# A change to a kernel

A Trainium2 kernel in raw Bass. Each change is traced through the code before it is run; then its result is given, and at the end why.

## The inputs

From the reference program:

~~~python
kernel_name = 'mk_lm_tower_d1_tok_ids512_r4_37d9fa'
~~~

The reference program's inputs, by name, type and shape:

~~~text
x: int32 [8, 1024]
L0_tok_emb_2: float32 [25000, 128]
L0_tok_emb_3: float32 [25000, 128]
L0_tok_emb_4: float32 [25000, 128]
L0_tok_proj_w: float32 [128, 384]
L0_tok_proj_b: float32 [128]
L0_attn_dw: float32 [128, 128, 3]
L0_attn_db: float32 [128]
L0_attn_wq_cr: float32 [128, 128]
L0_attn_bq_cr: float32 [128]
L0_attn_wk_cr: float32 [128, 128]
L0_attn_bk_cr: float32 [128]
L0_attn_wv_cr: float32 [128, 128]
L0_attn_bv_cr: float32 [128]
L0_attn_ln_cr_g: float32 [128]
L0_attn_ln_cr_b: float32 [128]
L0_attn_wq_d: float32 [128, 128]
L0_attn_bq_d: float32 [128]
L0_attn_wk_d: float32 [128, 128]
L0_attn_bk_d: float32 [128]
L0_attn_wv_d: float32 [128, 128]
L0_attn_bv_d: float32 [128]
L0_attn_ln_d_g: float32 [128]
L0_attn_ln_d_b: float32 [128]
L0_attn_wq_c: float32 [128, 128]
L0_attn_bq_c: float32 [128]
L0_attn_wk_c: float32 [128, 128]
L0_attn_bk_c: float32 [128]
L0_attn_wv_c: float32 [128, 128]
L0_attn_bv_c: float32 [128]
L0_attn_ln_c_g: float32 [128]
L0_attn_ln_c_b: float32 [128]
L0_attn_temp: float32 []
L0_attn_gw: float32 [3, 384]
L0_attn_gb: float32 [3]
L0_ffn_W_router: float32 [128, 32]
L0_ffn_b_router: float32 [32]
L0_ffn_W_up: float32 [8, 128, 341]
L0_ffn_b_up: float32 [8, 341]
L0_ffn_W_down: float32 [32, 341, 128]
L0_ffn_b_down: float32 [32, 128]
~~~

## The kernel

This version passes the check below. Parts that the changes do not touch are left out, as marked.

~~~python
from contextlib import ExitStack
import concourse.bass as bass
from concourse import mybir
ALU = mybir.AluOpType
ACT = mybir.ActivationFunctionType
AX_X = mybir.AxisListType.X
F32 = mybir.dt.float32
F32R = mybir.dt.float32r
BF16 = mybir.dt.bfloat16
I32 = mybir.dt.int32
F16 = mybir.dt.float16
B, S, C = 8, 1024, 128
P = 128
NT = S // P
TOK = B * S
TT = TOK // P
# ... lines 17 to 19 left out
NE, GROUP = 32, 4
# ... lines 21 to 24 left out
TOPK = TOK // NE
HALVES = TOPK // P
# ... lines 27 to 34 left out
EH = NE // SHARES
CHUNKS = P // EH
SPLIT = 576
# ... lines 38 to 41 left out
for _name, _width in (("conv", 3 * C), ("k_d", C), ("qk_c", 2 * C), ("v_d", VW), ("v_c", VW), ("k_cr", C), ("v_cr", VW)):
    WCOL[_name] = (_at, _at + _width)
    _at += _width
WSPLIT = _at
for _name, _width in (("v_nat", 3 * C), ("q_cr", C), ("q_d", C), ("proj", 3 * C), ("router", NE)):
    WCOL[_name] = (_at, _at + _width)
    _at += _width
WALL = _at
COL = dict(db=0, bq_cr=1, bk_cr=2, bq_d=3, bk_d=4, ln_g=5, ln_b=8, bv=11, gw=14)
NCOL = 23
ROW, _at = {}, 0
for _name, _width in (("proj_b", C), ("bqk_c", 2 * C), ("bv", 3 * C), ("ln_g", 3 * C), ("ln_b", 3 * C),
                      ("b_router", NE), ("gb", 3), ("temp", 1)):
    ROW[_name] = (_at, _at + _width)
    _at += _width
NROW = _at
CON, _at = {}, 0
for _name, _width in (("ident", P), ("same", P), ("upto", P), ("after", P), ("pair", P), ("pair_below", P),
                      ("below", P), ("slot", TOPK),
                      ("slotcol", HALVES), ("slotmid", HALVES)):
    CON[_name] = (_at, _at + _width)
    _at += _width
NCON = _at
NEAR = 2 * P
WHO = dict(gram="av", xT="av", qk_raw="v", down="av", k_d="av", k_cr="av", q_c="av", k_c="av",
           v_cr="v", v_dc="v", x2T="a", route="v", probT="a")
AHEAD_OF_LOOP = """gram0 gram1 gram2 gram3 gram4 gram5 xT0 k_d0 gram6 gram7 v_dc0 gram8 qk_raw0 qk_raw1 v_dc1 v_dc2 v_dc3
    xT1 qk_raw2 qk_raw3 k_d1 down0 k_cr0 v_cr0 v_cr1"""
FIRST = ("v_dc4 v_dc5 | v_dc6 v_dc7", "k_c0 k_c1 | q_c0", "gram0+ | ", "| gram1+", "| gram2+", "q_c1 | gram3+",
         "| gram4+", "gram5+ |", "gram6+ |", "| gram7+", "xT0+ | gram8+", "k_d0+ | qk_raw0+", "qk_raw1+ | v_dc0+",
         "| gram0++", "xT1+ |", "k_d1+ | qk_raw2+", "down0+ | qk_raw3+", "k_cr0+ | gram1++", "| v_cr0+",
         "v_cr1+ | v_dc1+", "k_c0+ | gram2++", "k_c1+ | v_dc2+ v_dc3+", "x2T0 q_c0+ | v_dc4+ gram3++",
         "route0 | v_dc5+ gram4++")
SECOND = ("v_dc6 | v_dc7", "| gram5+", "| q_c1", "xT0+ |", "gram6+ | v_dc0+", "k_d0+ | v_dc1+",
          "gram7+ | v_dc2+", "qk_raw0+ | v_dc3+", "| gram8+", "x2T1- | qk_raw1+", "| route1-", "| gram0++", "xT1+ |",
          "k_d1+ | qk_raw2+", "down0+ | qk_raw3+", "k_cr0+ | gram1++", "| v_cr0+", "| gram2++",
          "k_c0+ | v_cr1+", "k_c1+ | v_dc4+", "q_c0+ | gram3++", "gram4++ | v_dc5+", "x2T0 | v_dc6+", "gram5++ v_dc7+ | route0")
STEADY = ("| xT0+", "q_c1 | ", "k_d0+ | v_dc0+", "gram6+ | v_dc1+", "qk_raw0+ | v_dc2+", "gram7+ | v_dc3+",
          "qk_raw1+ |", "gram8+ |", "|", "x2T1- |", "xT1+ | route1-", "k_d1+ | qk_raw2+", "down0+ | qk_raw3+",
# ... lines 81 to 87 stand in the diff
N = B * UNITS
TAIL = 14
ITEMS = [named(word, 0) for word in AHEAD_OF_LOOP.split()]
PRE = len(ITEMS)
BANK = [k % 4 for k in range(PRE)]
PLACED = {}
for _b in range(B + 1):
    for _i, _line in enumerate(DRAIN if _b == B else LAST if _b == B - 1 else FIRST if _b == 0 else SECOND if _b == 1 else STEADY):
        for _where, _part in enumerate(_line.split("|")):
            _kept = [n for n in (named(word, _b) for word in _part.split()) if 0 <= n[1] < B]
            PLACED[_b * UNITS + _i, _where] = range(len(ITEMS), len(ITEMS) + len(_kept))
            ITEMS += _kept
AT = {item: k for k, item in enumerate(ITEMS)}
SLOT_OF = {ITEMS[k]: s for (s, _), ks in PLACED.items() for k in ks}
A_COUNT, V_COUNT = [0], [0]
for _name, _s, _j in ITEMS:
    A_COUNT.append(A_COUNT[-1] + ("a" in WHO[_name] and (_name, _j) != ("gram", NT)))
    V_COUNT.append(V_COUNT[-1] + ("v" in WHO[_name] and (_name, _j) != ("gram", 0)))
def a_done(*item):
    return A_COUNT[AT[item] + 1]
def v_done(*item):
    return V_COUNT[AT[item] + 1]
def routed(s, j):
    return range(*((0, 4), (4, 7 if s == B - 1 else 8), (7, 8))[j])
def items_at(s):
    return (*PLACED.get((s, 0), ()), *PLACED.get((s, 1), ()))
PARTS = NT * (2 * BR - 1)
def part(i, half=None):
    t, br = i // BR, i % BR
    return t * (2 * BR - 1) + max(2 * br - 1, 0) + ((1 if br else 0) if half is None else half) + 1
UNIT_LONG = 4.9
USED_AT = dict(first=1.5, half0=2.2, half1=2.6, second=4.8)
HELD = dict(item=2.7, half=1.7)
BEFORE, TURNED_ON, _last, _free = {}, {}, {BANK[k]: k for k in range(PRE)}, [0.0, 0.0, 0.0]
for k in range(4, PRE):
    BEFORE[k] = k - 4
for _s in range(N + TAIL):
    _turns = [(_s - 1, half) for half in range(2 if (_s - 1) % BR else 1)] if 0 <= _s - 1 < N else []
    _users = [(k, "first") for k in PLACED.get((_s, 0), ())] + [(_turn, f"half{_turn[1]}") for _turn in _turns]
# ... lines 127 to 136 left out
def build_program(nc, x_tok, emb, weights, cols, rows, consts, cand_bits, w_up, b_up, w_down, out):
    table = nc.dram_tensor("token_table", (TOK, XW), F32, kind="Internal").ap()
    with ExitStack() as ctx:
        def sb(name, shape, dt=F32):
            return ctx.enter_context(nc.sbuf_tensor(name, shape, dt))
        def sem(name):
            return ctx.enter_context(nc.semaphore(name))
        attn = ExitStack()
        def asb(name, shape, dt=F32):
            return attn.enter_context(nc.sbuf_tensor(name, shape, dt))
        scores = ctx.enter_context(nc.psum_tensor("scores", [P, 4 * 512], F32))
        turned = ctx.enter_context(nc.psum_tensor("turned", [P, 2 * 512], F32))
        mixed = ctx.enter_context(nc.psum_tensor("mixed", [P, 2 * 512], F32))
# ... lines 150 to 156 left out
        probT = v12_0[:].rearrange("p t i c -> p (t i c)")[:, 0:SHARES * TT // CHUNKS * P]
# ... lines 158 to 283 left out
        u_ok = sem("u_ok")
        z_g = sem("z_g")
        h1_ok = sem("h1_ok")
        st2_ok = sem("st2_ok")
        mv2_ok = sem("mv2_ok")
        ve2_ok = sem("ve2_ok")
        pow2_ok = sem("pow2_ok")
        rstd2_ok = sem("rstd2_ok")
        x2_ok = sem("x2_ok")
        route_v = sem("route_v")
        route_e = sem("route_e")
        prob_ok = sem("prob_ok")
        h1_stored = [sem(f"h1_stored{j}") for j in range(2)]
        row_stored = [sem(f"row_stored{j}") for j in range(2)]
        def W(name, a=0, n=None):
            lo, hi = WCOL[name]
            return w[:, lo + a:(lo + a + n if n else hi)]
        def split(name, a=0, n=None):
            lo, hi = WCOL[name]
            hi = lo + a + n if n else hi
            return w_hi[:, lo + a:hi], w_lo[:, lo + a:hi]
        def R(name):
            return row[:, ROW[name][0]:ROW[name][1]]
        ident = con[:, 0:P]
        def xP_half(x, half):
            return x[:].rearrange("p (w c) -> p w c", w=2)[:, :, half * 256:(half + 1) * 256]
        def by_parity(x):
            return x.rearrange("p (i w) -> p w i", w=2)
        def gramT_of(t):
            return gramT[:, 0 if t == 0 else 3 if t == NT - 1 else 1 + t % 2]
        def bank(k):
            return scores[:, (k % 4) * 512:(k % 4 + 1) * 512]
        def shared_bank(j):
            return (turned[:, 512:1024], mixed[:, 512:1024], turned[:, 0:512], mixed[:, 0:512])[j]
        folded = bank(0)[:, C:4 * C]
        col_means = bank(3)[:, C:C + 2]
        qk_means = bank(1)[:, C:3 * C]
        v_means = bank(2)[:, C:C + 2 * VW]
        def item_bank(k):
# ... lines 323 to 329 stand in the diff
            xf = x_tok.rearrange("b (t p) -> (b t) p", p=P)
            sp.wait_ge(setup_g, 1)
            sp.dma_start(xwi[:, 2:P + 2], xf).then_inc(tok_loaded, 16)
            sp.dma_start(xwi[1:TT, 0:2], xf[0:TT - 1, P - 2:P]).then_inc(tok_loaded, 16)
            sp.dma_start(xwi[0:TT - 1, P + 2:P + 3], xf[1:TT, 0:1], allow_slow_non_contiguous=True).then_inc(tok_loaded, 16)
            sp.dma_start(con[:], consts[:, 0:NEAR]).then_inc(con_in, 16)
            sp.dma_start(row[:], rows).then_inc(loaded, 16)
            sp.dma_start(col[:], cols).then_inc(loaded, 16)
            sp.dma_start(w[:], weights).then_inc(loaded, 16)
            sp.dma_start(bits_i[:], cand_bits[0]).then_inc(bits_in, 16)
            sp.dma_start(bits_x[:], cand_bits[1]).then_inc(bits_in, 16)
            for b in range(B):
                for half in range(2):
                    t = b * NT + half * 4
                    sp.wait_ge(h1_ok, t + 4)
                    sp.dma_start(tokens_out[:, t:t + 4, :], h1[:, half * 4:half * 4 + 4, :]).then_inc(h1_stored[half], 16)
                    sp.wait_ge(prob_ok, b * 2 + half + (1 if t + 4 < TT else 2))
                    sp.dma_start(table_out[:, t:t + 4, :], trow[:, half * 4:half * 4 + 4, :]).then_inc(row_stored[half], 16)
        @block.tensor
        def _(pe):
            def product(dst, lhs, rhs, first_one=True, last_one=True):
                pe.matmul(dst, lhs[0], rhs[0], start=first_one, stop=False)
                pe.matmul(dst, lhs[0], rhs[1], start=False, stop=False)
                return pe.matmul(dst, lhs[1], rhs[0], start=False, stop=last_one)
            def setup():
                pe.wait_ge(con_in, 16)
                for g in range(3):
                    pe.wait_ge(ids_ready, g + 1)
                    pe.transpose(shared_bank(g)[:, 0:TT], hashed[:, g, (1 if g < 2 else 0):(1 if g < 2 else 0) + P],
                                 ident[0:TT, 0:TT]).then_inc(ids_turned, 1)
                pe.wait_ge(loaded, 48)
                pe.wait_ge(setup_g, 7)
                pe.wait_ge(setup_v, 3)
                pe.matmul(bank(0)[:, 0:9], mean_w[:], gate_w[:], start=True, stop=True).then_inc(setup_t, 1)
                pe.wait_ge(setup_v, 7)
                for i in range(BR):
                    pe.matmul(bank(1)[:, 3 * i:3 * i + 3], W("v_nat", i * C, C), gate_w[:, 3 * i:3 * i + 3],
                              start=True, stop=True)
                for i in range(BR):
# ... lines 369 to 375 left out
                for i, name in enumerate(("cr", "d")):
# ... lines 377 to 402 left out
            def gram_item(s, j, dst):
# ... lines 404 to 408 left out
                if j < NT:
                    pe.wait_ge(gathered[j % 4], (s * (NT // 4) + j // 4 + 1) * (3 * 16))
                    for g in range(3):
                        last = pe.transpose(dst[:, g * P:(g + 1) * P], gram[:, j % 4, g, :], ident)
                return last
            def xT_item(s, half, dst):
                pe.wait_ge(x_ready, s * NT + half * 4 + 4)
                for j in range(4):
                    last = pe.transpose(dst[:, j * P:(j + 1) * P], xn[:, half * 4 + j, :], ident)
# ... lines 418 to 424 left out
            def down_item(s, dst):
                pe.wait_ge(xP_a, s * 2 + 2)
                pe.wait_ge(xP_v, s * 2 + 2)
                for tap, at in enumerate((XODD - 1, 0, XODD)):
# ... lines 429 to 448 left out
            def cos_item(which, s, half, dst):
                pe.wait_ge(qk_ready, s * 2 + half + 1)
                for j in range(4):
                    last = pe.transpose(dst[:, j * P:(j + 1) * P], qk_raw[:, half * 4 + j, which * C:(which + 1) * C], ident)
                return last
            def x2T_item(s, j, dst):
                pe.wait_ge(x2_ok, s * NT + routed(s, j)[-1] + 1)
                for i, t in enumerate(routed(s, j)):
                    last = pe.transpose(dst[:, i * P:(i + 1) * P], trow[:, t, 0:C], ident)
                return last
            def route_item(s, j, dst):
                pe.wait_ge(item_a, a_done("x2T", s, j))
                for i, t in enumerate(routed(s, j)):
# ... lines 462 to 464 left out
            def probT_item(j, dst):
                blocks = range(j * 2, min(j * 2 + 2, TT // CHUNKS - 1))
                pe.wait_ge(route_v, (blocks[-1] + 1) * 10)
                for h in range(SHARES):
                    for i, u in enumerate(blocks):
                        at = (h * len(blocks) + i) * P
                        last = pe.transpose(dst[:, at:at + P],
                                            prob[:, h, u * CHUNKS:(u + 1) * CHUNKS, :].rearrange("p c e -> p (c e)"), ident)
# ... lines 473 to 519 left out
            def turn(n, half):
# ... lines 521 to 524 left out
                for j in range(4):
                    last = pe.transpose(dst[:, j * P:(j + 1) * P], probs[:, n % 2, half * 512 + j * P:half * 512 + (j + 1) * P], ident)
# ... lines 527 to 570 left out
        @block.vector
        def _(dve):
            def setup():
# ... lines 574 to 578 left out
                for i in range(BR):
                    step(dve.tensor_scalar(gate_w[:, 3 * i:3 * i + 3], col[:, COL["gw"] + 3 * i:COL["gw"] + 3 * i + 3],
                                           col[:, COL["ln_g"] + i:COL["ln_g"] + i + 1], None, ALU.mult))
# ... lines 582 to 592 left out
                for i, name in enumerate(("q_cr", "q_d")):
# ... lines 594 to 599 left out
                for i, name in enumerate(("q_cr", "q_d")):
                    last = dve.tensor_scalar(W(name), W(name), float(C), q_shift[:, i:i + 1], ALU.mult, ALU.add)
# ... lines 602 to 606 left out
                for i, name in enumerate(("v_cr", "v_d", "v_c")):
# ... lines 608 to 612 left out
                step(dve.tensor_scalar(v_mean[:], v_mean[:], 1.0 / C, None, ALU.mult))
                dve.wait_ge(setup_v, 13)
                for i, name in enumerate(("v_cr", "v_d", "v_c")):
# ... lines 616 to 619 left out
                for i, name in enumerate(("v_cr", "v_d", "v_c")):
# ... lines 621 to 627 left out
                for i, name in enumerate(("k_cr", "k_d")):
                    dve.tensor_scalar(W(name), folded[:, i * C:(i + 1) * C], SCALE / C, None, ALU.mult)
                step(dve.tensor_scalar(col[:, COL["bk_cr"]:COL["bk_d"] + 1:2], folded[:, 2 * C:2 * C + 2], SCALE / C, None, ALU.mult))
# ... lines 631 to 634 left out
            def without_means():
                dve.wait_ge(setup_t, 4)
                for at, mean in ((col[:, COL["db"]:COL["db"] + 1], col_means[:, 0:1]),
                                 (col[:, COL["bk_d"]:COL["bk_d"] + 1], col_means[:, 1:2]),
                                 (R("bqk_c"), qk_means), (bias_row[:, VW:3 * VW], v_means)):
                    last = dve.scalar_tensor_tensor(out=at, in0=mean, scalar=-float(C), in1=at, op0=ALU.mult, op1=ALU.add)
                last.then_inc(weights_ready, 1)
            def hashes():
# ... lines 643 to 649 left out
                def modulo(v, quot, quot_i):
                    step(dve.tensor_scalar(quot, v, 1.0 / VOCAB, None, ALU.mult))
                    step(dve.tensor_copy(quot_i, quot))
                    step(dve.tensor_copy(quot, quot_i))
                    step(dve.scalar_tensor_tensor(out=v, in0=quot, scalar=-float(VOCAB), in1=v,
                                                  op0=ALU.mult, op1=ALU.add))
                    step(dve.tensor_scalar(quot, v, 0.0, float(VOCAB), ALU.is_lt, ALU.mult))
                    step(dve.tensor_tensor(v, v, quot, ALU.add))
                    step(dve.tensor_scalar(quot, v, float(VOCAB), -float(VOCAB), ALU.is_ge, ALU.mult))
                    step(dve.tensor_tensor(v, v, quot, ALU.add))
                def longer(g, size):
                    step(dve.scalar_tensor_tensor(out=hashed[:, g, 0:size], in0=(hashed[:, g - 1, 0:size] if g else xw[:, 0:size]),
                                                  scalar=64.0, in1=xw[:, g + 1:g + 1 + size], op0=ALU.mult, op1=ALU.add))
# ... lines 663 to 665 left out
                for g, size in enumerate((P + 1, P + 1, P)):
# ... lines 667 to 698 left out
            def cos_scale(s):
# ... lines 700 to 702 left out
                dve.tensor_scalar(inv_norm[:, 0:2 * NT:2], inv_norm[:, 0:2 * NT:2], inv_temp[:, 0:1], None,
                                  ALU.mult).then_inc(norm_v, 1)
                dve.wait_ge(norm_v, s * 2 + 2)
                for half in range(2):
                    part_qk = qk_raw[:, half * 4:half * 4 + 4, :].rearrange("p t (w c) -> p (t w) c", c=C)
                    dve.tensor_tensor(part_qk, part_qk, inv_norm[:, half * 8:half * 8 + 8].unsqueeze(2).to_broadcast([P, 8, C]),
                                      ALU.mult).then_inc(qk_ready, 1)
# ... lines 710 to 721 left out
            def route_probs(s, j):
# ... lines 723 to 729 left out
                dve.tensor_tensor(prob[:, :, s * NT + t0:s * NT + t0 + m, :].rearrange("p h t e -> p t h e"),
                                  r_exp[:, 0:m, :].rearrange("p t (h e) -> p t h e", e=EH),
                                  r_inv[:, 0:m].unsqueeze(2).unsqueeze(3).to_broadcast([P, m, SHARES, EH]), ALU.mult).then_inc(route_v, 1)
                dve.tensor_tensor(trow[:, t0:t0 + m, C:XW], r_exp[:, 0:m, :], inverse, ALU.mult).then_inc(prob_ok, 1)
# ... lines 734 to 768 left out
            def output(n):
# ... lines 770 to 772 left out
                dve.tensor_tensor(o[:, t % 4, br, 0:C + 3], mixed[:, 0:C + 3], gain[:, br, 0:C + 3], ALU.mult).then_inc(o_ok, 1)
# ... lines 774 to 780 left out
            def tile_gate_logits(n):
                m = n % 2
                dve.wait_ge(rstd_ok, n + 1)
                dve.tensor_tensor(logit9[:, m, :, 0:BR], o[:, n % 4, :, C:C + 3].rearrange("p i g -> p g i"),
                                  rstd[:, m, :].unsqueeze(1).to_broadcast([P, 3, BR]), ALU.mult).then_inc(logit_c, 1)
# ... lines 786 to 789 left out
            def tile_gate(n):
# ... lines 791 to 794 left out
                dve.scalar_tensor_tensor(out=gate_r[:, m, :], in0=gate_e[:, m, :], scalar=gate_inv[:, m:m + 1],
                                         in1=rstd[:, m, :], op0=ALU.mult, op1=ALU.mult).then_inc(gate_r_ok, 1)
                dve.tensor_scalar(gate[:, m, :], gate_e[:, m, :], gate_inv[:, m:m + 1], None, ALU.mult).then_inc(scale_ok, 1)
# ... lines 798 to 801 left out
                for br in range(BR):
                    if br:
                        dve.wait_ge(u_part, n * (BR - 1) + br)
                    last = dve.scalar_tensor_tensor(out=u[:, m, br, :], in0=o[:, n % 4, br, 0:C], scalar=gate_r[:, m, br:br + 1],
                                                    in1=u[:, m, br - 1, :] if br else h[:, (b % 2) * NT + t, :],
                                                    op0=ALU.mult, op1=ALU.add)
# ... lines 808 to 848 left out
        @block.scalar
        def _(act):
            def high(k, dst, src, bias=0.0):
                act.wait_ge(item_full, k + 1)
                act.activation(dst, src, ACT.Identity, bias=bias).then_inc(item_a, 1)
            def gram_copy(k, t):
                act.wait_ge(item_full, k + 1)
                src, dst = item_bank(k)[:, 0:3 * P].rearrange("p (g t) -> p g t", t=P), gramT_of(t)
                for g0, g1, at in (((0, 2, slice(1, P)), (2, 3, slice(2, P))) if t == 0 else
                                   ((0, 1, slice(0, P)), (1, 3, slice(0, P - 1))) if t == NT - 1 else
                                   ((0, 3, slice(0, P)),)):
                    last = act.activation(dst[:, g0:g1, at], src[:, g0:g1, at], ACT.Identity)
# ... lines 861 to 868 left out
            def evict(k):
# ... lines 870 to 873 left out
                elif name == "xT":
# ... lines 875 to 878 left out
                    act.activation(xP_half(xP_hi, j), by_parity(xT_hi[s % 2][:, at]), ACT.Identity).then_inc(xP_a, 1)
# ... lines 880 to 887 left out
                elif name == "x2T":
                    tiles = routed(s, j)
                    act.wait_ge(item_full, k + 1)
                    act.activation(x2T[:, tiles[0] % 4 * P:(tiles[-1] % 4 + 1) * P], item_bank(k)[:, 0:len(tiles) * P],
                                   ACT.Identity).then_inc(item_a, 1)
                elif name == "probT":
                    m = min(2, TT // CHUNKS - 1 - j * 2) * P
                    act.wait_ge(item_full, k + 1)
                    act.wait_ge(pv_done, (B - 1) * UNITS)
                    act.activation(probT.rearrange("p (h c) -> p h c", h=SHARES)[:, :, j * 2 * P:j * 2 * P + m],
                                   item_bank(k)[:, 0:SHARES * m].rearrange("p (h c) -> p h c", h=SHARES),
                                   ACT.Identity).then_inc(item_a, 1)
# ... lines 900 to 918 left out
            def keep_turned(n, half):
# ... lines 920 to 923 left out
                act.activation(pT[:, n % 2, half * 512:half * 512 + 512], shared_bank(TURNED_ON[n, half]), ACT.Identity).then_inc(pT_ok, 1)
            def normalise(s, half):
                act.wait_ge(ln1_rstd, s * 2 + half + 1)
                for t in range(half * 4, half * 4 + 4):
                    act.activation(xn[:, t, :], h[:, (s % 2) * NT + t, :], ACT.Identity, bias=shift1[:, t:t + 1],
                                   scale=rstd1[:, t:t + 1]).then_inc(x_ready, 1)
            def tile_x2(n):
# ... lines 931 to 934 left out
                act.activation(trow[:, t, 0:C], h1[:, t, :], ACT.Identity, bias=shift2[:, m:m + 1],
                               scale=rstd2[:, m:m + 1]).then_inc(x2_ok, 1)
            act.wait_ge(setup_g, 4)
            act.activation(warm_up[:], m_half[:, 0:1], ACT.Identity)
# ... lines 939 to 977 left out
        @block.gpsimd
        def _(pool):
# ... lines 980 to 990 left out
            def token_rstd(s, half):
# ... lines 992 to 995 left out
                pool.tensor_scalar(move, mv1[:, half * 4:half * 4 + 4, 0], -1.0, None, ALU.mult)
# ... lines 997 to 1000 left out
                pool.tensor_tensor(move, move, part, ALU.mult).then_inc(ln1_rstd, 1)
# ... lines 1002 to 1007 left out
            def tile_rstd(n):
# ... lines 1009 to 1011 left out
                pool.tensor_tensor(sum_sq[:, m, :], s, s, ALU.mult).then_inc(rstd_g, 1)
                pool.wait_ge(rstd_g, n * 3 + 1)
                pool.nop(nofuse=True)
                pool.tensor_scalar(var_eps[:, m, :], sum_sq[:, m, :], LN_EPS, None, ALU.mult).then_inc(rstd_g, 1)
# ... lines 1016 to 1020 left out
            def tile_sum(n):
                m, t, b = n % 2, n % NT, n // NT
                pool.wait_ge(scale_ok, n + 1)
                pool.tensor_tensor(zb[:, m, :, :], R("ln_b").rearrange("p (i c) -> p i c", c=C),
                                   gate[:, m, :].unsqueeze(2).to_broadcast([P, BR, C]), ALU.mult).then_inc(z_g, 1)
# ... lines 1026 to 1033 left out
            def tile_rstd2(n):
# ... lines 1035 to 1038 left out
                pool.tensor_scalar(shift2[:, m:m + 1], mv2[:, m, 0:1], -1.0, None, ALU.mult)
# ... lines 1040 to 1043 left out
                pool.tensor_tensor(shift2[:, m:m + 1], shift2[:, m:m + 1], rstd2[:, m:m + 1], ALU.mult).then_inc(rstd2_ok, 1)
# ... lines 1045 to 1086 left out
        first_part.__exit__(None, None, None)
        attn.close()
        experts(nc, ctx, consts, con, prob, probT, (bits_i, bits_x, bits_in), (*h1_stored, *row_stored), scores, turned, mixed, table,
                w_up, b_up, w_down, out)
def experts(nc, ctx, consts, con, prob, probT, bits, stored, scores, turned, mixed, table, w_up, b_up, w_down, out):
    CT = TT // CHUNKS
# ... lines 1093 to 1096 left out
    OUT_OF_REACH = 2.0 * TOK
    def sb(name, shape, dt=F32):
        return ctx.enter_context(nc.sbuf_tensor(name, shape, dt))
    def sem(name):
        return ctx.enter_context(nc.semaphore(name))
    far = sb("far", [P, NCON - NEAR])
    far_in = sem("far_in")
    def K(name):
        lo, hi = CON[name]
        return con[:, lo:hi] if hi <= NEAR else far[:, lo - NEAR:hi - NEAR]
    ident = K("ident")
    less_one = sb("less_one", [P, P], F16)
    less_two = sb("less_two", [P, P], F16)
    fours = sb("fours", [NE + 1, P], F16)
    limits = sb("limits", [NE + 1, 2], F16)
    bits_i, bits_x, bits_in = bits
    odd = sb("odd", [P, SHARES, CT * P - SPLIT])
    below = sb("below", [P, CT * P], BF16)
    below_a = sb("below_a", [P, CT * P - SPLIT], BF16)
# ... lines 1116 to 1122 left out
    upto_bf = sb("upto_bf", [P, P], BF16)
    after_bf = sb("after_bf", [P, P], BF16)
    below_bf = sb("below_bf", [P, P], BF16)
    slot_bf = sb("slot_bf", [P, TOPK], BF16)
# ... lines 1127 to 1129 left out
    far_down = sb("far_down", [P, P], BF16)
    pair_bf = sb("pair_bf", [P, P], BF16)
    pair_below_bf = sb("pair_below_bf", [P, P], BF16)
# ... lines 1133 to 1135 left out
    before = sb("before", [TT, NE])
    reached = sb("reached", [TT, NE, TOPK], BF16)
# ... lines 1138 to 1149 left out
    xT = sb("xT", [P, 2, TOPK])
    hid = sb("hid", [FP, 2, FC, TOPK])
    yw = sb("yw", [P, EB, HALVES, C])
    less_ok = sem("less_ok")
    limits_set = sem("limits_set")
    prob_turned = sem("prob_turned")
    prob_copied = sem("prob_copied")
    made = sem("made")
# ... lines 1158 to 1187 left out
    x_in = [sem(f"x_in{j}") for j in range(XB)]
    xt_t = sem("xt_t")
    xt_v = sem("xt_v")
    up_t = sem("up_t")
    hid_a = sem("hid_a")
    down_t = sem("down_t")
    y_v = sem("y_v")
    added = sem("added")
    ones_set = sem("ones_set")
    rows_out = out.rearrange("b s c -> (b s) c")
    def lap(e, buffers):
        return (e // buffers + 1) * 16
    rank_bank, down_bank = mixed[:, 512:1024], mixed[:, 0:512]
    up_bank = scores[:, 1024:2048]
    TRIPLES = [range(0, 1)] + [range(e, min(e + 3, NE)) for e in range(1, NE, 3)]
    FIRST_TRIPLES = 3
    TRIPLE_AT = {0: 3, 3: 4, 6: 5, 11: 6, 14: 7, 16: 8, 18: 9, 21: 10, 24: 11}
    PLACE_BANK = (2, 3, 0, 1, 0)
    IN_LOOP = {1: 2, 10: 3, 13: 4}
    ROUNDS = 3
    UNREAD_TO = 14
    def rounds_of(e):
        return range(min(e * ROUNDS, BITS), min((e + 1) * ROUNDS, BITS))
    def total_at(h):
        return (turned[:, 0:1], turned[:, 400:401])[h]
    def thr_at(h):
        return (turned[:, 512:512 + EH], turned[:, 404:404 + EH])[h]
    def place_bank(g):
        return scores[:, PLACE_BANK[g] * 512:PLACE_BANK[g] * 512 + (GROUP_AT[g + 1] - GROUP_AT[g]) * TT]
    def group_of(e):
        return sum(e >= at for at in GROUP_AT[1:])
    def pairs(g):
        return range(GROUP_AT[g] // PAIR, GROUP_AT[g + 1] // PAIR)
    def pair_columns(mask, j):
        return mask[:, j * PAIR:(j + 1) * PAIR, :].rearrange("p e t -> p (e t)")
    def group_columns(mask, g):
        return mask[:, GROUP_AT[g]:GROUP_AT[g + 1], :].rearrange("p e t -> p (e t)")
    def row_bank(half):
        return turned[:, half * 512:(half + 1) * 512]
# ... lines 1227 to 1233 stand in the diff
        sp.dma_start(bup[:], b_up.rearrange("p g c -> p (g c)")).then_inc(bup_in, 16)
        def load_up(g):
            if g >= 2:
                sp.wait_ge(up_t, (g - 1) * GROUP)
            sp.dma_start(wu[:, g % 2, :], w_up[g, :, :]).then_inc(wu_in[g % 2], 16)
        def load_down(e):
            if e >= EB:
                sp.wait_ge(down_t, e - EB + 1)
            sp.dma_start(wd[:, e % EB, :, :], w_down[e, :, :].rearrange("(c p) h -> p c h", p=FP)).then_inc(wd_in[e % EB], 16)
        for e in range(NE):
            if e % GROUP == 0:
                load_up(e // GROUP)
            load_down(e)
    @block.tensor
    def _(pe):
        for h in range(SHARES):
            last = pe.transpose(scores[:, h * P:(h + 1) * P],
                                prob[:, h, (CT - 1) * CHUNKS:CT * CHUNKS, :].rearrange("p c e -> p (c e)"), ident)
        last.then_inc(prob_turned, 1)
        pe.wait_ge(less_ok, 2)
        pe.wait_ge(limits_set, 2)
        def total(h, k):
            pe.wait_ge(cand_ok[h], k + 1)
            if h > 0:
                pe.wait_ge(counted[h], k + 1)
            pe.matmul(total_at(h), fours[:], limits[:, 0:1], start=True, stop=False)
            pe.wait_ge(counted_a[h], k + 1)
            pe.matmul(total_at(h), less_one[:], count_a[:, h:h + 1], start=False, stop=False)
            pe.wait_ge(counted[h], k + 1)
            pe.matmul(total_at(h), less_two[:], count[:, h:h + 1], start=False, stop=True).then_inc(totalled[h], 1)
        def unread(n, bank):
            for _ in range(n):
                pe.matmul(scores[:, bank * 512:bank * 512 + TOPK], ones_bf[:], slot_bf[:], start=True, stop=True)
        def total_last(h):
            pe.wait_ge(cand_ok[h], BITS)
            pe.wait_ge(counted[h], BITS)
            pe.matmul(total_at(h), fours[:], limits[:, 1:2], start=True, stop=False)
            pe.matmul(total_at(h), less_one[:], count[:, h:h + 1], start=False, stop=True).then_inc(totalled[h], 1)
        def thresholds(h):
            pe.wait_ge(cand_ok[h], BITS + 1)
            pe.transpose(thr_at(h), cand[0:EH, h:h + 1].bitcast(F32).to_broadcast([EH, P]), ident[0:EH, 0:EH]
# ... lines 1275 to 1289 left out
        pe.wait_ge(made, 7)
# ... lines 1291 to 1306 left out
        def places_within(g):
# ... lines 1308 to 1310 left out
            pe.matmul(place_bank(g), far_down[:], group_columns(over, g), start=True, stop=False)
            pe.matmul(place_bank(g), upto_bf[:], group_columns(tie, g), start=False, stop=False)
        def places_before(g):
            pe.wait_ge(sums_a, g + 1)
            for i, j in enumerate(pairs(g)):
                at = place_bank(g)[:, i * P:(i + 1) * P]
                pe.matmul(at, tile_sums[:, 0, j:j + 1].to_broadcast([P, P]), pair_bf[:], start=False, stop=False)
                last = pe.matmul(at, tile_sums[:, 1, j:j + 1].to_broadcast([P, P]), pair_below_bf[:], start=False,
                                 stop=(j == pairs(g)[-1]))
            last.then_inc(place_t, 1)
        def rank(g):
# ... lines 1322 to 1324 left out
            for i, e in enumerate(TRIPLES[g]):
                dst = rank_bank[0:TT, i * P:(i + 1) * P]
                pe.matmul(dst, chosen[:, e, 1:TT + 1], upto_bf[:], start=True, stop=False)
                last = pe.matmul(dst, chosen[:, e, 0:TT], after_bf[:], start=False, stop=True)
            last.then_inc(rank_t, 1)
        def rows_before(g):
            e0, e1 = TRIPLES[g][0], TRIPLES[g][-1] + 1
            pe.wait_ge(rank_a, g + 1)
            pe.matmul(rank_bank[0:TT, 3 * P:3 * P + e1 - e0], below_bf[0:TT, 0:TT], ranks[:, e0:e1, P - 1],
                      start=True, stop=True).then_inc(before_t, 1)
        def rows(g):
            pe.wait_ge(reached_ok, TRIPLES[g][-1] + 1)
            for half in range(HALVES):
                if g >= 1:
                    pe.wait_ge((row_v, row_a)[half], g)
                for i, e in enumerate(TRIPLES[g]):
# ... lines 1341 to 1343 left out
        def turn(e):
# ... lines 1345 to 1349 left out
            for half in range(HALVES):
                last = pe.transpose(scores[:, (e % 2) * 512 + half * P:(e % 2) * 512 + (half + 1) * P],
                                    xg[:, e % XB, half, 0:C], ident)
            last.then_inc(xt_t, 1)
        def up(e):
# ... lines 1355 to 1362 left out
            for c in range(FC):
                n = FP if c < FC - 1 else FP - 1
                last = pe.matmul(up_bank[0:n, c * TOPK:(c + 1) * TOPK], wu[:, g % 2, c * FP:c * FP + n],
# ... lines 1366 to 1394 left out
        places_within(1)
        places_before(1)
        pe.wait_ge(ones_set, 2)
        unread(4, 1)
        rank(2)
        unread(2, 1)
        rows_before(2)
        turn(0)
        unread(2, 1)
        rows(2)
        up(0)
        turn(1)
        for e in range(NE):
            down(e)
            totals(rounds_of(e)[0:1])
            if e in TRIPLE_AT:
                rank(TRIPLE_AT[e])
            if e + 1 < NE:
                up(e + 1)
            if e in TRIPLE_AT:
                rows_before(TRIPLE_AT[e])
            totals(rounds_of(e)[1:2])
            if e + 2 < NE:
                turn(e + 2)
            if e in IN_LOOP:
                sums(IN_LOOP[e])
            if e in TRIPLE_AT:
                if rounds_of(e):
                    pe.wait_ge(cand_ok[1], rounds_of(e)[1] + 2)
                rows(TRIPLE_AT[e])
            if e in IN_LOOP:
                places_within(IN_LOOP[e])
                places_before(IN_LOOP[e])
            elif e < UNREAD_TO:
                unread(8 if e in TRIPLE_AT else 4, (e + 1) % 2)
            totals(rounds_of(e)[2:])
    @block.vector
    def _(dve):
        DONE, HC = (CT - 1) * P, CT * P
        for h in range(SHARES):
# ... lines 1435 to 1445 stand in the diff
        dve.wait_ge(bits_in, 32)
        def count_bit(h, k, tokens):
            dve.wait_ge(cand_ok[h], k + 1)
            dve.tensor_scalar(below[:, 0:tokens], probT[:, h * HC:h * HC + tokens], cand[:, h:h + 1].bitcast(F32), None,
                              ALU.is_lt, ALU.add, accum_out=count[:, h:h + 1]).then_inc(counted[h], 1)
        def settle_bit(h, k):
            dve.tensor_tensor(if_kept[:], cand[:, h:h + 1], bits_i[:, bass.ds(k + 1, 1)], ALU.bitwise_or).then_inc(both_ok[h], 1)
            dve.tensor_tensor(if_dropped[:], cand[:, h:h + 1], bits_x[:, bass.ds(k, 1)], ALU.bitwise_xor).then_inc(both_ok[h], 1)
            dve.wait_ge(both_ok[h], k * 2 + 2)
            dve.wait_ge(totalled[h], k + 1)
            dve.scalar_tensor_tensor(out=cand[:, h:h + 1].bitcast(F32), in0=total_at(h), scalar=if_dropped[:].bitcast(F32),
                                     in1=if_kept[:].bitcast(F32), op0=ALU.max, op1=ALU.min).then_inc(cand_ok[h], 1)
        def keep_thresholds(h):
            dve.wait_ge(thr_t, h + 1)
            dve.tensor_copy(thr[:, h * EH:(h + 1) * EH], thr_at(h)).then_inc(thr_v, 1)
        def later_count(ks):
            for k in ks:
                count_bit(1, k, SPLIT if k < BITS - 1 else HC)
        def later_settle(ks):
            for k in ks:
                settle_bit(1, k)
                if k == BITS - 1:
                    keep_thresholds(1)
        with dve.Fori(0, (BITS - 1) // STEP) as g:
            for j in range(STEP):
                count_bit(0, g * STEP + j, SPLIT)
                settle_bit(0, g * STEP + j)
        for k in range((BITS - 1) // STEP * STEP, BITS - 1):
            count_bit(0, k, SPLIT)
            settle_bit(0, k)
        dve.wait_ge(prob_copied, 1)
        count_bit(0, BITS - 1, HC)
        settle_bit(0, BITS - 1)
        keep_thresholds(0)
        def compare(mask, g, op):
            e0, e1 = GROUP_AT[g], GROUP_AT[g + 1]
            h = e0 // EH
            dve.wait_ge(thr_v, h + 1)
            return dve.tensor_tensor(mask[:, e0:e1, :], prob[:, h, :, e0 - h * EH:e1 - h * EH].rearrange("p t e -> p e t"),
                                     thr[:, e0:e1].unsqueeze(2).to_broadcast([P, e1 - e0, TT]), op)
# ... lines 1486 to 1493 left out
        def choose(g):
# ... lines 1495 to 1499 left out
            dve.scalar_tensor_tensor(out=chosen[:, e0:e1, 1:TT + 1], in0=place_bank(g).rearrange("p (e t) -> p e t", t=TT),
                                     scalar=float(TOPK), in1=reach_bf[:, e0:e1, :], op0=ALU.is_le, op1=ALU.mult
# ... lines 1502 to 1507 left out
        def reach(g):
# ... lines 1509 to 1512 left out
            for e in TRIPLES[g]:
                dve.tensor_scalar(reached[:, e, :], slot_bf[0:TT, :], before[:, e:e + 1], None,
                                  ALU.is_gt).then_inc(reached_ok, 1)
        dve.wait_ge(far_in, 16)
        def find_rows(g):
            e0, e1, m = TRIPLES[g][0], TRIPLES[g][-1] + 1, len(TRIPLES[g])
            dve.wait_ge(row_t, HALVES * g + 1)
            for i, e in enumerate(TRIPLES[g]):
                k = e * HALVES
                dve.tensor_scalar(less[:, k, :], row_bank(0)[:, i * RW:i * RW + P],
                                  K("slotcol")[:, 0:1], None, ALU.is_lt, ALU.add, accum_out=n_less[:, k:k + 1])
# ... lines 1524 to 1529 left out
            dve.tensor_scalar(second, second, 0.5, P / 2.0, ALU.mult, ALU.add)
            at = slice(e0 * HALVES, e1 * HALVES)
            dve.tensor_scalar(slot_f[:, at], tile_no[:, at], float(P), -float(P), ALU.mult, ALU.add).then_inc(slots_v, 1)
# ... lines 1533 to 1540 left out
        def copy_x(e):
# ... lines 1542 to 1544 left out
            dve.tensor_copy(xT[:, e % 2, :], scores[:, (e % 2) * 512:(e % 2) * 512 + TOPK]).then_inc(xt_v, 1)
        def weigh(e):
# ... lines 1547 to 1549 left out
            for half in range(HALVES):
                last = dve.tensor_scalar(yw[:, e % EB, half, :],
                                         down_bank[:, half * C:(half + 1) * C],
                                         xg[:, e % XB, half, C + e:C + e + 1], None, ALU.mult)
# ... lines 1554 to 1559 left out
        dve.tensor_scalar(odd[:, 1, :].bitcast(I32), probT[:, HC + SPLIT:2 * HC].bitcast(I32), 1, None, ALU.bitwise_or
                          ).then_inc(odd_later, 1)
        for e in range(NE):
            first, second, third = (rounds_of(e)[j:j + 1] for j in range(ROUNDS))
            later_count(first)
            weigh(e)
            later_settle(first)
            later_count(second)
            if e in TRIPLE_AT:
                reach(TRIPLE_AT[e])
            later_settle(second)
            if e + 2 < NE:
                copy_x(e + 2)
            if e in TRIPLE_AT:
                find_rows(TRIPLE_AT[e])
            later_count(third)
            if e in IN_LOOP:
                choose(IN_LOOP[e])
            later_settle(third)
            if e > 0 and e + 1 in IN_LOOP:
                find_over(IN_LOOP[e + 1])
                find_ties(IN_LOOP[e + 1])
    @block.scalar
    def _(act):
        act.activation(less_one[:], K("same"), ACT.Identity, scale=-4.0).then_inc(less_ok, 1)
        act.activation(less_two[:], K("same"), ACT.Identity, scale=-8.0).then_inc(less_ok, 1)
        act.wait_ge(odd_ok, 2)
        act.activation(probT.rearrange("p (h c) -> p h c", h=SHARES)[:, :, (CT - 1) * P:],
                       scores[:, 0:SHARES * P].rearrange("p (h c) -> p h c", h=SHARES), ACT.Identity).then_inc(prob_copied, 1)
        def count_bit(h, k):
            act.wait_ge(cand_ok[h], k + 1)
            act.activation(below_a[:], odd[:, h, :], ACT.Sign, bias=cand[:, h:h + 1].bitcast(F32), scale=-1.0,
                           accum_out=count_a[:, h:h + 1]).then_inc(counted_a[h], 1)
        def later_count(ks):
            for k in ks:
                if k < BITS - 1:
                    count_bit(1, k)
        with act.Fori(0, BITS - 1) as k:
            count_bit(0, k)
# ... lines 1599 to 1611 stand in the diff
            at = slice(pairs(g)[0], pairs(g)[-1] + 1)
            act.activation(tile_sums[:, :, at], down_bank[:, 0:2 * NE // PAIR].rearrange("t (m j) -> t m j", m=2)[:, :, at],
                           ACT.Identity).then_inc(sums_a, 1)
        def keep_ranks(g):
            e0, e1 = TRIPLES[g][0], TRIPLES[g][-1] + 1
            act.wait_ge(rank_t, g + 1)
            act.activation(ranks[:, e0:e1, 0:P], rank_bank[0:TT, 0:(e1 - e0) * P].rearrange("p (e t) -> p e t", t=P),
                           ACT.Identity).then_inc(rank_a, 1)
        def find_rows(g):
            e0, e1, m = TRIPLES[g][0], TRIPLES[g][-1] + 1, len(TRIPLES[g])
            act.wait_ge(row_t, HALVES * g + 2)
            for i, e in enumerate(TRIPLES[g]):
                k = e * HALVES + 1
                act.activation(less[:, k, :], row_bank(1)[:, i * RW:i * RW + P], ACT.Sign,
                               bias=K("slotmid")[:, 1:2], scale=-1.0, accum_out=n_less[:, k:k + 1])
            at = slice(e0 * HALVES + 1, (e1 - 1) * HALVES + 2, HALVES)
            act.activation(tile_no[:, at], row_bank(1)[:, 0:m * RW].rearrange("p (i r) -> p i r", r=RW)[:, :, P],
                           ACT.Identity).then_inc(row_a, 1)
        def silu(e):
            act.wait_ge(up_t, e + 1)
            if e >= 2:
                act.wait_ge(down_t, e - 1)
            for c in range(FC):
                n = FP if c < FC - 1 else FP - 1
                k = e // GROUP * FC + c
                last = act.activation(hid[0:n, e % 2, c, :], up_bank[0:n, c * TOPK:(c + 1) * TOPK], ACT.Silu,
                                      bias=bup[0:n, k:k + 1])
            last.then_inc(hid_a, 1)
        keep_sums(0)
        keep_ranks(0)
        find_rows(0)
        keep_ranks(1)
        keep_sums(1)
        find_rows(1)
        keep_ranks(2)
        find_rows(2)
        act.wait_ge(ones_set, 2)
        silu(0)
        act.wait_ge(odd_later, 1)
        for e in range(NE):
            later_count(rounds_of(e)[0:1])
            if e in TRIPLE_AT:
                keep_ranks(TRIPLE_AT[e])
            later_count(rounds_of(e)[1:2])
            if e + 1 < NE:
                silu(e + 1)
            if e in IN_LOOP:
                keep_sums(IN_LOOP[e])
            if e in TRIPLE_AT:
                find_rows(TRIPLE_AT[e])
# ... lines 1662 to 1667 stand in the diff
        pool.memset(ranks[:, :, P + 1:RW], 0.0).then_inc(made_g, 1)
# ... lines 1669 to 1674 stand in the diff
            if e >= XB:
                pool.wait_ge(y_v, e - XB + 1)
            for half in range(HALVES):
                k = e * HALVES + half
                pool.indirect_dma_start(xg[:, e % XB, half, :], None, table,
                                        bass.IndirectOffsetOnAxis(ap=slots[:, k:k + 1], axis=0)).then_inc(x_in[e % XB], 16)
        def scatter(e):
            if e >= 1:
                pool.wait_ge(added, e * 32)
            pool.wait_ge(y_v, e + 1)
            for half in range(HALVES):
                k = e * HALVES + half
                pool.indirect_dma_start(rows_out, bass.IndirectOffsetOnAxis(ap=slots[:, k:k + 1], axis=0),
                                        yw[:, e % EB, half, :], None, compute_op=ALU.add).then_inc(added, 16)
        for kept in stored:
            pool.wait_ge(kept, 16 * B)
        for e in range(AHEAD):
            gather(e)
        for e in range(NE):
            if e + AHEAD < NE:
                gather(e + AHEAD)
            scatter(e)
        pool.wait_ge(added, NE * 32)
def kernel(**inputs):
    import numpy as np
    import concourse.bacc as bacc
    from concourse.bass_utils import run_bass_kernel_spmd
    g = {k: np.ascontiguousarray(v) for k, v in inputs.items()}
    def a(name):
        return g["L0_attn_" + name]
    zero3 = np.zeros((C, VW - C), np.float32)
    parts = [a("dw").transpose(1, 2, 0).reshape(C, 3 * C), a("wk_d"), a("wq_c").T, a("wk_c").T, a("wv_d").T, zero3,
             a("wv_c").T, zero3, a("wk_cr"), a("wv_cr").T, zero3]
    parts += [a(f"wv_{br}") for br in ("cr", "d", "c")]
    parts += [a("wq_cr"), a("wq_d")]
    parts += [g["L0_tok_proj_w"].reshape(C, 3, C).transpose(2, 1, 0).reshape(C, 3 * C)]
    parts += [g["L0_ffn_W_router"]]
    weights = np.ascontiguousarray(np.concatenate(parts, axis=1))
    gw = a("gw").reshape(3, 3, C).transpose(2, 1, 0).reshape(C, 9)
    cols = np.ascontiguousarray(np.concatenate(
# ... lines 1715 to 1722 left out
    consts = np.ascontiguousarray(np.concatenate([
        np.eye(P), (i[:, None] % EH) == (i[None, :] % EH), i[:, None] <= i[None, :], i[:, None] > i[None, :],
        i[:, None] // TT == i[None, :] // TT, (i[:, None] // TT == i[None, :] // TT) & (i[:, None] < i[None, :]),
        i[:, None] < i[None, :], np.broadcast_to(np.arange(1, TOPK + 1), (P, TOPK)),
# ... lines 1727 to 1744 left out
~~~

## The check

Each version is built for the chip and then run in the instruction-level simulator with its race detector on. The run must end, and the outputs must be finite and agree with the reference within bounds. A version can fail by a data race, a semaphore race, a deadlock, NaN or inf, wrong values, a read of memory that it has not written, or a refusal by the build. The simulator fills memory that was never written with NaN and refuses most reads of bytes that still belong to an earlier tile.

## Change 1, to the kernel above

~~~diff
--- before.py
+++ after.py
@@ -81,7 +81,7 @@
           "k_cr0+ | ", "| v_cr0+", "v_cr1+ | gram0++", "k_c0+ | gram1++", "k_c1+ | v_dc4+", "q_c0+ | gram2++",
           "gram3++ | v_dc5+", "gram4++ | v_dc6+", "x2T0 | v_dc7+", "gram5++ | route0", "|")
 LAST = tuple(line + extra for line, extra in zip(STEADY, ("",) * 4 + (" probT0", "", " probT1", "", " probT2") + ("",) * 15))
-DRAIN = ("|", "|", "|", "probT3- |", "|", "x2T1- |", "route1- |", "|", "x2T2- |", "route2- |")
+DRAIN = ("|", "|", "|", "probT3- |", "|", "x2T1- |", "| route1-", "|", "x2T2- |", "route2- |")
 def named(word, b):
     bare = word.rstrip("+-")
     return bare[:-1], b + word.count("+") - word.count("-"), int(bare[-1])
@@ -323,7 +323,7 @@
             return shared_bank(BANK[k])
         tokens_out = out.rearrange("b (t p) c -> p (b t) c", p=P)
         table_out = table.rearrange("(t p) x -> p t x", p=P)
-        first_part = nc.Block()
+        first_part = nc.Block(no_gpsimd_drain=True)
         block = first_part.__enter__()
         @block.sync
         def _(sp):
@@ -1227,7 +1227,7 @@
     def triple_of(e):
         return (e + 2) // 3
     ctx.enter_context(nc.allow_low_precision(reason="counts are whole numbers of at most 2048, which float16 holds exactly"))
-    block = ctx.enter_context(nc.Block())
+    block = ctx.enter_context(nc.Block(no_gpsimd_drain=True))
     @block.sync
     def _(sp):
         sp.dma_start(far[:], consts[:, NEAR:NCON]).then_inc(far_in, 16)
@@ -1435,11 +1435,6 @@
             dve.memset(cand[:, h:h + 1], 1 << (BITS - 1)).then_inc(cand_ok[h], 1)
         dve.tensor_scalar(odd[:, 0, 0:DONE - SPLIT].bitcast(I32), probT[:, SPLIT:DONE].bitcast(I32), 1, None, ALU.bitwise_or
                           ).then_inc(odd_ok, 1)
-        dve.memset(fours[:], 4.0).then_inc(limits_set, 1)
-        for j, limit in enumerate((2 * (TOK - TOPK) - CHUNKS * (HC - SPLIT), TOK - TOPK)):
-            dve.memset(limits[0:NE, j:j + 1], limit / NE)
-            last = dve.memset(limits[NE:NE + 1, j:j + 1], 0.5)
-        last.then_inc(limits_set, 1)
         dve.wait_ge(prob_turned, 1)
         dve.tensor_scalar(odd[:, 0, DONE - SPLIT:].bitcast(I32), scores[:, 0:P].bitcast(I32), 1, None, ALU.bitwise_or
                           ).then_inc(odd_ok, 1)
@@ -1599,13 +1594,6 @@
         act.wait_ge(bup_in, 16)
         act.activation(warm[:], bup[:, 0:1], ACT.Silu)
         act.wait_ge(far_in, 16)
-        act.activation(upto_bf[:], K("upto"), ACT.Identity).then_inc(made, 1)
-        act.activation(after_bf[:], K("after"), ACT.Identity).then_inc(made, 1)
-        act.activation(below_bf[:], K("below"), ACT.Identity).then_inc(made, 1)
-        act.activation(slot_bf[:], K("slot"), ACT.Identity).then_inc(made, 1)
-        act.activation(far_down[:], ident, ACT.Identity, scale=-OUT_OF_REACH).then_inc(made, 1)
-        act.activation(pair_bf[:], K("pair"), ACT.Identity).then_inc(made, 1)
-        act.activation(pair_below_bf[:], K("pair_below"), ACT.Identity).then_inc(made, 1)
         act.wait_ge(made_g, 1)
         def keep_sums(g):
             act.wait_ge(sums_t, g + 1)
@@ -1662,6 +1650,13 @@
             later_count(rounds_of(e)[2:])
     @block.gpsimd
     def _(pool):
+        for j, limit in enumerate((2 * (TOK - TOPK) - CHUNKS * (CT * P - SPLIT), TOK - TOPK)):
+            pool.memset(limits[0:NE, j:j + 1], limit / NE)
+            last = pool.memset(limits[NE:NE + 1, j:j + 1], 0.5)
+        last.then_inc(limits_set, 1)
+        pool.wait_ge(limits_set, 1)
+        pool.memset(fours[:], 4.0).then_inc(limits_set, 1)
+        pool.wait_ge(limits_set, 2)
         pool.memset(ones_bf[:], 1.0)
         pool.memset(chosen[:, :, 0:1], 0.0)
         pool.memset(ranks[:, :, P:P + 1], 1.0)
@@ -1669,6 +1664,12 @@
         pool.wait_ge(made_g, 1)
         for j in range(2):
             pool.memset(hid[96:FP, j, FC - 1, :], 1.0).then_inc(ones_set, 1)
+        pool.wait_ge(ones_set, 2)
+        pool.wait_ge(far_in, 16)
+        for copy, name in ((upto_bf, "upto"), (after_bf, "after"), (below_bf, "below"), (slot_bf, "slot"), (pair_bf, "pair"),
+                           (pair_below_bf, "pair_below")):
+            pool.tensor_copy(copy[:], K(name)).then_inc(made, 1)
+        pool.tensor_scalar(far_down[:], ident, -OUT_OF_REACH, None, ALU.mult).then_inc(made, 1)
         def gather(e):
             if e == 0 or triple_of(e) != triple_of(e - 1):
                 pool.wait_ge(slots_ok, triple_of(e) + 1)
~~~

### Trace

1. The hunks, in order.
- a. `DRAIN` line 6: `route1-` moves from part 0 to part 1 of its slot. This touches `PLACED`, the bank choice, `item_a` and `item_full`.
- b. First block: `nc.Block(no_gpsimd_drain=True)`. This touches the block end and the SBUF that `attn.close()` frees.
- c. The same flag on the experts block, which is the kernel's end.
- d. DVE loses the `fours` and `limits` memsets and both `limits_set` increments.
- e. ACT loses seven activations that increment `made`.
- f. Pool gains the `limits` and `fours` memsets at its start, with waits on `limits_set` at 1 and 2.
- g. Pool gains waits on `ones_set` 2 and `far_in` 16, six `tensor_copy` and one `tensor_scalar`, each incrementing `made`.

2. Hunk a, order and counts. For `_b = B = 8`, `route1-` names `("route", 7, 1)`. The line holds no other word, so `ITEMS` keeps the same order. `AT`, `A_COUNT`, `V_COUNT` and `SLOT_OF` are unchanged. Only the `PLACED` key moves, from `(8*UNITS+6, 0)` to `(8*UNITS+6, 1)`. `route_item` still begins with `pe.wait_ge(item_a, a_done("x2T", s, j))`, so it follows the ACT copy of `x2T1` from slot 5 in either part. The item's bank and `BEFORE` are recomputed by the loop over `_users`, which takes part 0 as `"first"`. `USED_AT` also has `second=4.8`. The lines that choose the bank for part 1 (127 to 136) are left out. The printed waits and counts are unchanged by this hunk.

3. Hunk f, values. `TOK = 8192` and `TOPK = 8192 // 32 = 256`. The old DVE code set `DONE, HC = (CT - 1) * P, CT * P`, so the new `CT * P - SPLIT` equals the old `HC - SPLIT`. `CT` is defined at the top of `experts`, before the Pool body. The second limit is 7936 / 32 = 248, the same number as before. `limits` is `[33, 2]` F16 and `fours` is `[33, 128]` F16. Both are in SBUF, which GpSimd may write. The partition ranges are 0:32, 32:33 and 0:33, so the starts are 0 and 32.

4. Hunk f, completion. Four memsets run: j=0 rows 0:32, j=0 row 32, j=1 rows 0:32, j=1 row 32. Only the last carries `then_inc(limits_set, 1)`. Does that increment cover the three earlier writes? The last memset names partition 32 alone, which core 2 serves, while rows 0:32 belong to cores 0 and 1. The Trainium skill, GPSIMD Engine Reference, states three things. An instruction completes when all eight cores report done, idle cores included. Each core starts the next instruction after finishing its share of the one before. Consecutive Pool instructions are no barrier for a read of what another core wrote. None of the four memsets reads, and they write disjoint bytes. Cores 0 and 1 report on the fourth memset only after their share of the third. The reader is PE, behind the semaphore, so the increment covers all four.

5. `limits_set` counts. The value goes to 1 after the fourth memset. `pool.wait_ge(limits_set, 1)` then holds the `fours` memset until that increment, and the value goes to 2. The first wait can be met only by the first increment, since the second is issued behind it. `pe.wait_ge(limits_set, 2)` needs both increments, and it stands before the first `pe.matmul(total_at(h), fours[:], limits[:, 0:1], ...)`. No ambiguous wait arises.

6. Hunk d, what DVE loses. The removed lines held no waits. The neighbours are now the `odd` tensor_scalar (`odd_ok` 1) and `dve.wait_ge(prob_turned, 1)`, followed by the second `odd` write. The two writes cover columns `0:DONE - SPLIT` and `DONE - SPLIT:`, which are disjoint. The second reads `scores`, not the first one's output. The removed memsets were therefore not separating a same-engine read after write.

7. Hunk e, what ACT loses. `act.wait_ge(far_in, 16)` stays, so `K("slotmid")` in `find_rows` is still covered. ACT's printed later lines read none of the seven tiles.

8. Hunk g, operands. `NEAR = 256` covers `ident` and `same`. The tiles `upto`, `after`, `pair`, `pair_below`, `below` and `slot` lie beyond it, in `far`, which `sp.dma_start(far[:], ...).then_inc(far_in, 16)` fills. `pool.wait_ge(far_in, 16)` precedes the copies. Shapes match: [128,128] for five of them and [128,256] for `slot`. The values are 0 or 1, and 1..256 for `slot`, all exact in bf16. `far_down` is `ident` times -16384 = -2^14, also exact. All operands are in SBUF. `ident` is `con[:, 0:128]`, written by the first block's DMA under `con_in`. PE waited on `con_in` 16 there, and Pool reaches this line only after the block boundary. `no_gpsimd_drain` names a drain, not the boundary itself.

9. `made` counts. There are seven increments before and after the change, and `pe.wait_ge(made, 7)` needs all of them. The order changed: `far_down` moves from fifth to seventh. The only printed wait is for 7, and order cannot matter to it. DVE's `reach` reads `slot_bf` after `before`, whose sums PE produces behind that wait. The lines in between (1509 to 1512) are left out.

10. Can the new Pool prefix block? `ones_set` reaches 2 from Pool's own two `hid` memsets, and `far_in` comes from SP's first DMA, which has no wait. Neither depends on PE. PE's waits on `limits_set` and `made` are therefore met before Pool reaches `pool.wait_ge(kept, 16 * B)` and `gather(0)`. No cycle forms.

11. Hunk b. Can a Pool instruction of the first block still be running when the experts block reuses freed SBUF? The printed Pool work there ends in semaphores that others consume. `tile_rstd2` increments `rstd2_ok` for `tile_x2`, whose `x2_ok` PE waits on in `x2T_item`. `tile_sum` increments `z_g` on the way to `h1`. The last lines of that Pool body (1045 to 1086) are left out, and the Trainium skill does not say what the flag omits. The new Pool memsets write fresh tiles at the very start of the second block. DVE wrote the same tiles at the same point before, and they still need the boundary against the other engines. The SP stores read `h1` and `trow`, and their allocation lines are left out.

12. Hunk c. Pool's last line is `pool.wait_ge(added, NE * 32)`. Each expert adds 2 × 16, so the total is 1024. All scatters into `out` have landed at that value. The last gather, e = 31, is consumed by `weigh(31)` before `y_v` reaches 32, which `scatter(31)` waits on. Nothing from Pool remains in flight at the end.

13. Weighing. No printed line gives a certain fault. The possible ones, in order, are a race at the first block's end from an unseen Pool tail, a race report on the three `limits` memsets without increments, and an unseen partial wait on `made`. The riskiest new access is PE's read of `limits` and `fours` written by Pool, closed by `pe.wait_ge(limits_set, 2)`. The copies out of `far` are closed by `pool.wait_ge(far_in, 16)` and `pe.wait_ge(made, 7)`. The version is expected to pass.

Verdict before the run: it passes the check (chance of passing: 72 in 100).

### Result

The version passed the check. It also gave the right result on a Trainium2 chip.

## Why change 1 passed

A near version failed with a data race:

~~~text
RaceCondition: Serialization hazard (Pool instruction with Q7 core 0 writing SBUF partitions 96-111 then Pool instruction with Q7 core 6 writing SBUF partitions 96-111): the earlier instruction is Pool instruction #1066 and engine Pool is only synchronized with Pool instructions through #1064 when the current instruction issues; two Q7 cores both reading, or both writing, the same 16 SBUF partitions at the same time can corrupt data and hang the Pool engine (seen on trn2 hardware). Make the Pool engine wait for the earlier instruction's completion before it issues the current one.
Earlier instruction:
[cut]
~~~

From that version to this one:

~~~diff
--- before.py
+++ after.py
@@ -1665,4 +1665,5 @@
         for j in range(2):
             pool.memset(hid[96:FP, j, FC - 1, :], 1.0).then_inc(ones_set, 1)
+        pool.wait_ge(ones_set, 2)
         pool.wait_ge(far_in, 16)
         for copy, name in ((upto_bf, "upto"), (after_bf, "after"), (below_bf, "below"), (slot_bf, "slot"), (pair_bf, "pair"),
~~~

The weak place is Pool's own sequence, where the change puts seven writes over all 128 partitions directly behind `pool.memset(hid[96:FP, j, FC - 1, :], 1.0)`. `pool.wait_ge(ones_set, 2)` holds the first `tensor_copy` until both memsets have completed.

The deciding rule comes from the near version's message: two Q7 cores must not write the same 16 SBUF partitions at once. It names partitions, not bytes, so separate tiles do not help. Without the wait, core 0 and then core 6 wrote partitions 96-111. On trn2 this has been seen to corrupt data and hang the engine, as the message says; no chip run of the near version is shown. The pair is likely the second `hid` memset (#1066) and the copy into `upto_bf`. Pool was synchronized only through #1064, likely the `ranks` memset whose increment `pool.wait_ge(made_g, 1)` waits for. `far_in` counts a DMA and says nothing about Pool's completion.

The same memsets stand in the kernel before the change. There, the printed Pool lines after them were only waits and indirect DMAs.

`pool.wait_ge(limits_set, 1)` likely does the same job between `limits[NE:NE + 1, ...]`, which starts at partition 32, and `fours[:]`. Its removal was not run.

The trace in hindsight. The trace missed the deciding hazard. Step 10 tested `pool.wait_ge(ones_set, 2)` only for deadlock, and step 13 named PE's read of `limits` as riskiest. Steps 5, 8 and 9 correctly closed the cross-engine orders, and their counts hold.

Step 4's "which core 2 serves" is false: the cores are counted from the operand's start partition, so core 0 serves partition 32 there. Its "disjoint bytes" is true but does not close a rule about partitions.

Steps 2, 9 and 11 rested on left-out lines, and step 8 guessed what `no_gpsimd_drain` omits. The simulator pass shows that none of step 13's three possible races was reported. The chip run separately gave the right result.

To carry over. When a change adds Pool instructions next to one whose output starts above partition 0, check that a wait that covers the earlier instruction's completion, or an explicit drain, stands between any two that start at different partitions and both write, or both read, the same 16 partitions, even in different tiles. The seven copies here all start at partition 0 and passed with no wait between them. A wait on the semaphore of a DMA that was issued without a wait for the earlier instruction does not give that order.
